# A change to a kernel

A Trainium2 kernel in Tile for eight cores. Each change is traced through the code before it is run; then its result is given, and at the end why.

## The kernel

This version passes the check below.

~~~python
import math
import ml_dtypes
import numpy as np
from concourse import bass, mybir
from concourse.kernels.custom_comms.operand import get_peer_info
from concourse.libnrt import ArmIdentity
F32 = mybir.dt.float32
BF16 = mybir.dt.bfloat16
ACT = mybir.ActivationFunctionType
ALU = mybir.AluOpType
AX = mybir.AxisListType
NCORES = 8
NH = 2
HB = 8
HT = 512
NJ = 4
NEG = -1.0e9
def input_shard_spec():
    ax = ("core_a", "core_b", "hbm")
    return {"x": (ax, None, None), "ctx_1024": (ax, None, None)}
def _consts():
    bf = ml_dtypes.bfloat16
    p = np.arange(128)
    ident = np.eye(128, dtype=np.float32)
    pool = np.zeros((128, 16), np.float32)
    pool[p, (p // 64) * 8 + (p % 64) // 8] = 1.0 / 64.0
    hm = np.zeros((128, 4), np.float32)
    hm[p, (p // 8) % 4] = 1.0
    ca = np.concatenate([ident, pool, hm], axis=1).astype(bf)
    lm = np.zeros((80, 8, 2, 64), np.float32)
    for k in range(64):
        lm[k, :, :, k] = 1.0
    for h in range(16):
        lm[64 + h, h // 2, h % 2, :] = 1.0
    cm = np.zeros((80, 8, 64), np.float32)
    q = np.arange(64)
    cm[:64] = np.where(q[:, None] > q[None, :], NEG, 0.0)[:, None, :]
    cb = np.concatenate([lm.reshape(80, 1024), cm.reshape(80, 512)], axis=1).astype(bf)
    ce = np.zeros((16, 8, 2, 64), np.float32)
    for e in range(16):
        ce[e, e // 2, e % 2, :] = 1.0
    return ca, cb, ce.reshape(16, 1024).astype(bf)
def kernel(tc, ins, outs):
    nc = tc.nc
    ins = {k: v[tuple(slice(None) for _ in v.shape)] for k, v in ins.items()}
    out = outs[0][:, :, :].flatten().rearrange("(r h j p d) -> r h p j d", r=NCORES, h=NH, j=NJ, p=128)
    ca_np, cb_np, ce_np = _consts()
    ca_d = nc.inline_tensor(ca_np, name="cst_a")
    cb_d = nc.inline_tensor(cb_np, name="cst_b")
    ce_d = nc.inline_tensor(ce_np, name="cst_e")
    from contextlib import ExitStack
    with ExitStack() as es:
        cp = es.enter_context(tc.tile_pool(name="const", bufs=1))
        wp = es.enter_context(tc.tile_pool(name="work", bufs=2))
        pp = es.enter_context(tc.tile_pool(name="psum", bufs=8, space=bass.MemoryType.PSUM))
        def ps(dtype=F32):
            return pp.tile([128, 512 if dtype == F32 else 1024], dtype, tag="ps", name="ps")
        def ct(shape, dtype, name):
            return cp.tile(shape, dtype, name=name)
        def wt(shape, dtype, name):
            return wp.tile(shape, dtype, name=name)
        xr = ins["x"].flatten().rearrange("(h j p d) -> h p j d", h=NH, j=NJ, p=128)
        cr = ins["ctx_1024"].flatten().rearrange("(h j p d) -> h p j d", h=NH, j=NJ, p=128)
        xin = [ct([128, NJ, 128], BF16, f"xin{h}") for h in range(NH)]
        cin = [ct([128, NJ, 128], BF16, f"cin{h}") for h in range(NH)]
        ca = ct([128, 148], BF16, "ca")
        cb = ct([80, 1536], BF16, "cb")
        ce = ct([16, 1024], BF16, "ce")
        wqkv = ct([128, 3072], BF16, "wqkv")
        wo = ct([128, 8, 128], BF16, "wo")
        xw = ct([128, 4, 128], BF16, "xw")
        we1 = ct([128, 16, 64], BF16, "we1")
        we3 = ct([128, 16, 64], BF16, "we3")
        we2 = ct([128, 8, 128], BF16, "we2")
        ws1 = ct([128, 128], BF16, "ws1")
        ws3 = ct([128, 128], BF16, "ws3")
        ws2 = ct([128, 128], BF16, "ws2")
        gw = ct([16, 128], BF16, "gw")
        gb = ct([128, 16], BF16, "gb")
        bo = ct([1, 128], BF16, "bo")
        b13 = ct([18, 128], BF16, "b13")
        b2a = ct([17, 128], BF16, "b2a")
        nc.sync.dma_start(xin[0][:], xr[0])
        nc.scalar.dma_start(ca[:], ca_d[:, :])
        nc.sync.dma_start(wqkv[:, 0:2048], ins["L0_attn_Wqkv"][:, 0:2048])
        nc.scalar.dma_start(cin[0][:], cr[0])
        nc.gpsimd.dma_start(xw[:, 1, :], ins["L0_xattn_Wk"][:, :])
        nc.gpsimd.dma_start(xw[:, 2, :], ins["L0_xattn_Wv"][:, :])
        nc.gpsimd.dma_start(xw[:, 0, :], ins["L0_xattn_Wq"][:, :])
        nc.gpsimd.dma_start(xw[:, 3, :], ins["L0_xattn_Wo"][:, :])
        nc.sync.dma_start(xin[1][:], xr[1])
        nc.sync.dma_start(wqkv[:, 2048:3072], ins["L0_attn_Wqkv"][:, 2048:3072])
        nc.sync.dma_start(cin[1][:], cr[1])
        nc.sync.dma_start(wo[:], ins["L0_attn_Wo"].rearrange("(h p) d -> p h d", p=128))
        nc.gpsimd.dma_start(cb[:], cb_d[:, :])
        nc.gpsimd.dma_start(bo[:], ins["L0_attn_bo"].rearrange("(o d) -> o d", o=1))
        nc.gpsimd.dma_start(gw[:], ins["L0_ffn_gate_w"][:, :])
        nc.gpsimd.dma_start(gb[:], ins["L0_ffn_gate_b"].rearrange("(o d) -> o d", o=1).broadcast_to([128, 16]))
        nc.sync.dma_start(we1[:], ins["L0_ffn_We1"].rearrange("e d i -> d e i"))
        nc.sync.dma_start(we3[:], ins["L0_ffn_We3"].rearrange("e d i -> d e i"))
        nc.sync.dma_start(we2[:], ins["L0_ffn_We2"].rearrange("(a b) i d -> (b i) a d", b=2))
        nc.gpsimd.dma_start(ce[:], ce_d[:, :])
        nc.sync.dma_start(ws1[:], ins["L0_ffn_ws1"][:, :])
        nc.sync.dma_start(ws3[:], ins["L0_ffn_ws3"][:, :])
        nc.sync.dma_start(ws2[:], ins["L0_ffn_ws2"][:, :])
        nc.gpsimd.dma_start(b13[0:8, :], ins["L0_ffn_be1"].rearrange("(a b) i -> a (b i)", b=2))
        nc.gpsimd.dma_start(b13[8:16, :], ins["L0_ffn_be3"].rearrange("(a b) i -> a (b i)", b=2))
        nc.gpsimd.dma_start(b13[16:17, :], ins["L0_ffn_bs1"].rearrange("(o d) -> o d", o=1))
        nc.gpsimd.dma_start(b13[17:18, :], ins["L0_ffn_bs3"].rearrange("(o d) -> o d", o=1))
        nc.gpsimd.dma_start(b2a[0:16, :], ins["L0_ffn_be2"][:, :])
        nc.gpsimd.dma_start(b2a[16:17, :], ins["L0_ffn_bs2"].rearrange("(o d) -> o d", o=1))
        ident = ca[:, 0:128]
        poolm = ca[:, 128:144]
        ones = ct([1, 128], BF16, "ones")
        nc.vector.memset(ones[:], 1.0)
        vaug = [ct([128, HB, 8, 18], BF16, f"vaug{h}") for h in range(NH)]
        vapad = [ct([128, 8, HB, 32], BF16, f"vapad{h}") for h in range(NH)]
        cta = [ct([17, HT], BF16, f"cta{h}") for h in range(NH)]
        for h in range(NH):
            nc.gpsimd.memset(vaug[h][:], 0.0)
            nc.gpsimd.memset(vaug[h][0:64, :, :, 8:9], 1.0)
            nc.gpsimd.memset(vaug[h][64:128, :, :, 17:18], 1.0)
            nc.gpsimd.memset(vapad[h][:], 0.0)
            nc.gpsimd.memset(cta[h][:], 1.0)
        wqT = ct([128, 8, 128], BF16, "wqT")
        wkT = ct([128, 8, 128], BF16, "wkT")
        xwT = ct([128, 4, 128], BF16, "xwT")
        gwT = ct([128, 16], BF16, "gwT")
        b13T = ct([128, 18], F32, "b13T")
        def wprep_x():
            t = ps(BF16)
            for k in range(4):
                nc.tensor.transpose(t[:, k * 128:(k + 1) * 128], xw[:, k, :], ident)
            nc.scalar.copy(xwT[:], t[:, 0:512].rearrange("p (a b) -> p a b", a=4))
        def wprep_a():
            for dst, off in ((wqT, 0), (wkT, 1024)):
                t = ps(BF16)
                for k in range(8):
                    nc.tensor.transpose(t[:, k * 128:(k + 1) * 128], wqkv[:, off + k * 128: off + (k + 1) * 128], ident)
                nc.scalar.copy(dst[:], t[:].rearrange("p (a b) -> p a b", a=8))
        def wprep_f():
            t = ps(BF16)
            nc.tensor.transpose(t[:, 0:16], gw[:], ident[0:16, 0:16])
            nc.tensor.transpose(t[:, 32:50], b13[:], ident[0:18, 0:18])
            nc.vector.tensor_copy(gwT[:], t[:, 0:16])
            nc.vector.tensor_copy(b13T[:], t[:, 32:50])
        def layernorm(src, name):
            st = wt([128, NJ, 6], F32, "st")
            mv = wt([128, NJ, 2], F32, "mv")
            for j in range(NJ):
                nc.vector.bn_stats(st[:, j, :], src[:, j, :])
            for j in range(NJ):
                nc.vector.bn_aggr(mv[:, j, :], st[:, j, :])
            lv = wt([128, NJ], F32, "lv")
            rs = wt([128, NJ], F32, "rs")
            ve = wt([128, NJ], F32, "ve")
            nc.vector.tensor_scalar(ve[:], mv[:, :, 1], 1e-5, None, op0=ALU.add)
            nc.scalar.activation(lv[:], ve[:], ACT.Ln)
            nc.scalar.activation(rs[:], lv[:], ACT.Exp, scale=-0.5)
            xn = wt([128, NJ, 128], BF16, name)
            for j in range(NJ):
                nc.vector.tensor_scalar(xn[:, j, :], src[:, j, :], mv[:, j, 0:1], rs[:, j:j + 1],
                                        op0=ALU.subtract, op1=ALU.mult)
            return xn
        def transpose4(xn, name, engine):
            t = ps(BF16)
            for j in range(NJ):
                nc.tensor.transpose(t[:, j * 128:(j + 1) * 128], xn[:, j, :], ident)
            o = wt([128, HT], BF16, name)
            if engine == "act":
                nc.scalar.copy(o[:], t[:, 0:512])
            else:
                nc.vector.tensor_copy(o[:], t[:, 0:512])
            return o
        S = [dict() for _ in range(NH)]
        def ctx_prep(h):
            cT = transpose4(cin[h], "ctxT", "act")
            kt = ps()
            nc.tensor.matmul(kt[:], lhsT=xwT[:, 1, :], rhs=cT[:], start=True, stop=True)
            ks = wt([128, HT], BF16, "ks")
            nc.scalar.copy(ks[:], kt[:])
            km = wt([128, HB, 4, 64], BF16, "km")
            for m in range(4):
                nc.gpsimd.tensor_scalar(km[:, :, m, :], ks[:].rearrange("p (b t) -> p b t", b=HB),
                                        ca[:, 144 + m:145 + m], None, op0=ALU.mult)
            for half in range(2):
                vp = ps()
                for bb in range(4):
                    b = half * 4 + bb
                    for h2 in range(2):
                        nc.tensor.matmul(vp[h2 * 64:(h2 + 1) * 64, bb * 128:(bb + 1) * 128],
                                         lhsT=cT[:, b * 64:(b + 1) * 64], rhs=xwT[:, 2, :], start=True, stop=True)
                for h2 in range(2):
                    src = vp[h2 * 64:(h2 + 1) * 64, :].rearrange("p (b c t d) -> p (b c) t d", b=4, c=8, t=2)[:, :, h2, :]
                    dst = vaug[h][h2 * 64:(h2 + 1) * 64, half * 4:half * 4 + 4, :, h2 * 9:h2 * 9 + 8].rearrange(
                        "p b c d -> p (b c) d")
                    nc.scalar.copy(dst, src)
            S[h]["km"] = km
        def attn(h):
            xn = layernorm(xin[h], "xn")
            xT = transpose4(xn, "xnT", "act")
            pt = ps()
            for j in range(NJ):
                nc.tensor.matmul(pt[:, j * 16:(j + 1) * 16], lhsT=xn[:, j, :], rhs=poolm, start=True, stop=True)
            P = wt([128, 64], BF16, "P")
            nc.vector.tensor_copy(P[:], pt[:, 0:64])
            ap_ = ps()
            for k in range(8):
                nc.tensor.matmul(ap_[:, k * 64:(k + 1) * 64], lhsT=wqkv[:, k * 128:(k + 1) * 128], rhs=P[:],
                                 start=True, stop=True)
            ag = wt([128, 8, 64], BF16, "ag")
            nc.vector.tensor_copy(ag[:], ap_[:].rearrange("p (a b) -> p a b", a=8))
            par = []
            for wi, (w, nm) in enumerate(((wkT, "pa"), (wqT, "ra"))):
                dst = wt([128, HB, 8, 2, 8], BF16, nm)
                banks = [ps(), ps()]
                for k in range(8):
                    for h2 in range(2):
                        nc.tensor.matmul(banks[h2][:, k * 64:(k + 1) * 64], lhsT=w[h2 * 64:(h2 + 1) * 64, k, :],
                                         rhs=ag[h2 * 64:(h2 + 1) * 64, k, :], start=True, stop=True)
                for h2 in range(2):
                    src = banks[h2][:].rearrange("p (k b i) -> p b k i", k=8, b=HB)
                    if h2 == 0:
                        nc.scalar.copy(dst[:, :, :, h2, :], src)
                    else:
                        nc.vector.tensor_copy(dst[:, :, :, h2, :], src)
                par.append(dst)
            pa, ra = par
            s1 = ps()
            for b in range(HB):
                nc.tensor.matmul(s1[:, b * 64:(b + 1) * 64], lhsT=pa[:, b].rearrange("p k t i -> p (k t i)"),
                                 rhs=xT[:, b * 64:(b + 1) * 64], start=True, stop=True)
            s2 = ps()
            for b in range(HB):
                j, b2 = b // 2, b % 2
                nc.tensor.matmul(s2[b2 * 64:(b2 + 1) * 64, j * 128:(j + 1) * 128], lhsT=xT[:, b * 64:(b + 1) * 64],
                                 rhs=ra[:, b].rearrange("p k t i -> p (k t i)"), start=True, stop=True)
            def softmax(s, n, m, nm):
                mx = wt([128, n], F32, nm + "m")
                v = s[:].rearrange("p (n m) -> p n m", n=n)
                nc.vector.tensor_reduce(mx[:], v, axis=AX.X, op=ALU.max)
                d = wt([128, n, m], F32, nm + "d")
                nc.vector.tensor_tensor(d[:], v, mx[:].unsqueeze(2).broadcast_to([128, n, m]), op=ALU.subtract)
                e = wt([128, n, m], BF16, nm + "e")
                nc.scalar.activation(e[:], d[:], ACT.Exp)
                sm = wt([128, n], F32, nm + "s")
                nc.vector.tensor_reduce(sm[:], e[:], axis=AX.X, op=ALU.add)
                rc = wt([128, n], F32, nm + "r")
                nc.vector.reciprocal(rc[:], sm[:])
                return e, rc
            e1, r1 = softmax(s1, 8, 64, "a")
            e2, r2 = softmax(s2, 64, 8, "b")
            p2 = wt([128, 64, 8], BF16, "p2")
            nc.vector.tensor_tensor(p2[:], e2[:], r2[:].unsqueeze(2).broadcast_to([128, 64, 8]), op=ALU.mult)
            def tr(src, nm):
                t = ps(BF16)
                for j in range(NJ):
                    nc.tensor.transpose(t[:, j * 128:(j + 1) * 128], src[:, j * 128:(j + 1) * 128], ident)
                o = wt([128, NJ, 128], BF16, nm)
                nc.scalar.copy(o[:], t[:, 0:512].rearrange("p (a b) -> p a b", a=NJ))
                return o
            p1T = tr(e1[:].rearrange("p n m -> p (n m)"), "p1T")
            p2T = tr(p2[:].rearrange("p n m -> p (n m)"), "p2T")
            ub = [ps(), ps()]
            for j in range(NJ):
                for b2 in range(2):
                    r = slice(b2 * 64, (b2 + 1) * 64)
                    nc.tensor.matmul(ub[b2][:, j * 128:(j + 1) * 128], lhsT=xn[r, j, :], rhs=p1T[r, j, :],
                                     start=True, stop=True)
            uT = wt([128, 16, NJ, 2, 8], BF16, "uT")
            for b2 in range(2):
                src = ub[b2][:].rearrange("p (j h i) -> p h j i", j=NJ, h=16)
                if b2 == 0:
                    nc.scalar.copy(uT[:, :, :, b2, :], src)
                else:
                    nc.vector.tensor_copy(uT[:, :, :, b2, :], src)
            va = ps()
            for hh in range(16):
                k, h2 = hh // 2, hh % 2
                nc.tensor.matmul(va[h2 * 64:(h2 + 1) * 64, k * 64:(k + 1) * 64],
                                 lhsT=wqkv[:, 2048 + hh * 64:2048 + (hh + 1) * 64],
                                 rhs=uT[:, hh].rearrange("p j t i -> p (j t i)"), start=True, stop=True)
            for h2 in range(2):
                r = slice(h2 * 64, (h2 + 1) * 64)
                for u in range(2):
                    src = va[r, :].rearrange("p (g u b i) -> p g u b i", g=4, u=2, b=HB)[:, :, u]
                    dst = vapad[h][r].rearrange("p (g u) b c -> p g u b c", u=2)[:, :, u, :, u * 16 + h2 * 8:u * 16 + h2 * 8 + 8]
                    if h2 == 0:
                        nc.scalar.copy(dst, src)
                    else:
                        nc.vector.tensor_copy(dst, src)
            ys = wt([128, HB, 128], BF16, "ys")
            for half in range(2):
                y = ps()
                for bb in range(4):
                    b = half * 4 + bb
                    for u in range(2):
                        for g in range(4):
                            nc.tensor.matmul(y[g * 32:(g + 1) * 32, bb * 128:(bb + 1) * 128],
                                             lhsT=vapad[h][:, 2 * g + u, b, :], rhs=wo[:, 2 * g + u, :],
                                             start=(u == 0), stop=(u == 1), tile_position=(0, 32 * g))
                nc.vector.tensor_tensor(ys[:, half * 4:half * 4 + 4, :], y[:].rearrange("p (b d) -> p b d", b=4),
                                        r1[:, half * 4:half * 4 + 4].unsqueeze(2).broadcast_to([128, 4, 128]), op=ALU.mult)
            ao = ps()
            nc.tensor.matmul(ao[:], lhsT=ones[:], rhs=bo[:].unsqueeze(1).broadcast_to([1, 4, 128]), start=True, stop=False,
                             skip_group_check=True)
            for b in range(HB):
                j, b2 = b // 2, b % 2
                nc.tensor.matmul(ao[b2 * 64:(b2 + 1) * 64, j * 128:(j + 1) * 128],
                                 lhsT=p2T[:, j, b2 * 64:(b2 + 1) * 64], rhs=ys[:, b, :], start=False, stop=True,
                                 skip_group_check=True)
            x1 = wt([128, NJ, 128], F32, "x1")
            nc.vector.tensor_tensor(x1[:], ao[:].rearrange("p (j d) -> p j d", j=NJ), xin[h][:], op=ALU.add)
            S[h]["x1"] = x1
        def xattn(h):
            x1, km = S[h]["x1"], S[h]["km"]
            xn = layernorm(x1, "xn")
            xT = transpose4(xn, "xnT", "act")
            qp = ps()
            nc.tensor.matmul(qp[:], lhsT=xwT[:, 0, :], rhs=xT[:], start=True, stop=True)
            qT = wt([128, HT], BF16, "qT")
            nc.scalar.copy(qT[:], qp[:])
            cmask = cb[:, 1024:1536]
            pts = []
            for quad in range(2):
                banks = [ps() for _ in range(4)]
                for g in range(4):
                    for u in range(2):
                        nc.tensor.matmul(banks[g][:, u * 256:(u + 1) * 256],
                                         lhsT=cb[:, (2 * g + u) * 128:(2 * g + u + 1) * 128],
                                         rhs=cmask[:, quad * 256:(quad + 1) * 256],
                                         start=(u == 0), stop=False, skip_group_check=True)
                for bb in range(4):
                    b = quad * 4 + bb
                    for u in range(2):
                        for g in range(4):
                            r = slice(32 * g, 32 * g + 32)
                            nc.tensor.matmul(banks[g][:, u * 256 + bb * 64:u * 256 + (bb + 1) * 64],
                                             lhsT=km[r, b, 2 * u:2 * u + 2, :].rearrange("p t k -> p (t k)"),
                                             rhs=qT[r, b * 64:(b + 1) * 64],
                                             start=False, stop=True, skip_group_check=True, tile_position=(32 * g, 0))
                p = wt([128, 4, 2, 4, 64], BF16, "pt")
                for g in range(4):
                    nc.scalar.activation(p[:, g].rearrange("p u b q -> p (u b q)"), banks[g][:], ACT.Exp,
                                         scale=1.0 / math.sqrt(8.0))
                pts.append(p)
            conc = wt([128, NJ, 128], BF16, "conc")
            for quad in range(2):
                av = ps()
                for bb in range(4):
                    b = quad * 4 + bb
                    jj, b2 = bb // 2, bb % 2
                    for k in range(8):
                        g, u = k // 2, k % 2
                        nc.tensor.matmul(av[b2 * 64:(b2 + 1) * 64, jj * 144 + k * 18:jj * 144 + (k + 1) * 18],
                                         lhsT=pts[quad][:, g, u, bb, :], rhs=vaug[h][:, b, k, :], start=True, stop=True)
                v = av[:, 0:288].rearrange("p (n c) -> p n c", c=9)
                rc = wt([128, 32], F32, "rcx")
                nc.vector.reciprocal(rc[:], v[:, :, 8])
                nc.vector.tensor_tensor(conc[:, quad * 2:quad * 2 + 2, :].rearrange("p j (h d) -> p (j h) d", d=8),
                                        v[:, :, 0:8], rc[:].unsqueeze(2).broadcast_to([128, 32, 8]), op=ALU.mult)
            cT = transpose4(conc, "concT", "act")
            xo = ps()
            for j in range(NJ):
                nc.tensor.matmul(xo[:, j * 128:(j + 1) * 128], lhsT=cT[:, j * 128:(j + 1) * 128], rhs=xwT[:, 3, :],
                                 start=True, stop=True)
            x2 = wt([128, NJ, 128], F32, "x2")
            nc.vector.tensor_tensor(x2[:], xo[:].rearrange("p (j d) -> p j d", j=NJ), x1[:], op=ALU.add)
            S[h]["x2"] = x2
        gbe = ct([128, 16], F32, "gbe")
        eps_i = ct([128, 16], F32, "eps_i")
        def gate_const():
            for e in range(16):
                nc.gpsimd.memset(eps_i[:, e:e + 1], -e * 2.0 ** -26)
            nc.gpsimd.tensor_tensor(gbe[:], gb[:], eps_i[:], op=ALU.add)
        def gate(h, xT):
            V = nc.vector
            gp = ps()
            for j in range(NJ):
                nc.tensor.matmul(gp[:, j * 16:(j + 1) * 16], lhsT=xT[:, j * 128:(j + 1) * 128], rhs=gwT[:],
                                 start=True, stop=True)
            g3 = gp[:, 0:64].rearrange("p (j e) -> p j e", e=16)
            mx = wt([128, NJ], F32, "gmx")
            V.tensor_reduce(mx[:], g3, axis=AX.X, op=ALU.max)
            d = wt([128, NJ, 16], F32, "gd")
            V.tensor_tensor(d[:], g3, mx[:].unsqueeze(2).broadcast_to([128, NJ, 16]), op=ALU.subtract)
            e = wt([128, NJ, 16], F32, "ge")
            nc.scalar.activation(e[:], d[:], ACT.Exp)
            sm = wt([128, NJ], F32, "gs")
            V.tensor_reduce(sm[:], e[:], axis=AX.X, op=ALU.add)
            rc = wt([128, NJ], F32, "gr")
            V.reciprocal(rc[:], sm[:])
            orig = wt([128, NJ, 16], F32, "gorig")
            V.tensor_tensor(orig[:], e[:], rc[:].unsqueeze(2).broadcast_to([128, NJ, 16]), op=ALU.mult)
            sc = wt([128, NJ, 16], F32, "gsc")
            V.tensor_tensor(sc[:], orig[:], gbe[:].unsqueeze(1).broadcast_to([128, NJ, 16]), op=ALU.add)
            s4 = sc[:].rearrange("p j (g c d) -> p (j g) c d", c=2, d=2)
            a, b = s4[:, :, :, 0], s4[:, :, :, 1]
            hi = wt([128, NJ * 4, 2], F32, "ghi")
            lo = wt([128, NJ * 4, 2], F32, "glo")
            V.tensor_tensor(hi[:], a, b, op=ALU.max)
            V.tensor_tensor(lo[:], a, b, op=ALU.min)
            t1 = wt([128, NJ * 4], F32, "gt1")
            t2 = wt([128, NJ * 4], F32, "gt2")
            t3 = wt([128, NJ * 4], F32, "gt3")
            V.tensor_tensor(t1[:], hi[:, :, 0], hi[:, :, 1], op=ALU.max)
            V.tensor_tensor(t2[:], hi[:, :, 0], hi[:, :, 1], op=ALU.min)
            V.tensor_tensor(t3[:], lo[:, :, 0], lo[:, :, 1], op=ALU.max)
            V.tensor_tensor(t2[:], t2[:], t3[:], op=ALU.max)
            gs = wt([128, NJ, 4], F32, "ggs")
            V.tensor_tensor(gs[:].rearrange("p j g -> p (j g)"), t1[:], t2[:], op=ALU.add)
            q4 = gs[:].rearrange("p j (c d) -> p j c d", d=2)
            ghi = wt([128, NJ, 2], F32, "gghi")
            glo = wt([128, NJ, 2], F32, "gglo")
            V.tensor_tensor(ghi[:], q4[:, :, :, 0], q4[:, :, :, 1], op=ALU.max)
            V.tensor_tensor(glo[:], q4[:, :, :, 0], q4[:, :, :, 1], op=ALU.min)
            u1 = wt([128, NJ], F32, "gu1")
            u2 = wt([128, NJ], F32, "gu2")
            V.tensor_tensor(u1[:], ghi[:, :, 0], ghi[:, :, 1], op=ALU.min)
            V.tensor_tensor(u2[:], glo[:, :, 0], glo[:, :, 1], op=ALU.max)
            V.tensor_tensor(u1[:], u1[:], u2[:], op=ALU.max)
            keep = wt([128, NJ, 4], F32, "gkeep")
            V.tensor_tensor(keep[:], gs[:], u1[:].unsqueeze(2).broadcast_to([128, NJ, 4]), op=ALU.is_ge)
            pen = wt([128, NJ * 4], F32, "gpen")
            V.tensor_scalar(pen[:], keep[:].rearrange("p j g -> p (j g)"), 1.0, 1.0e9, op0=ALU.subtract, op1=ALU.mult)
            ms = wt([128, NJ, 16], F32, "gms")
            V.tensor_tensor(ms[:].rearrange("p j (g c) -> p (j g) c", g=4), sc[:].rearrange("p j (g c) -> p (j g) c", g=4),
                            pen[:].unsqueeze(2).broadcast_to([128, NJ * 4, 4]), op=ALU.add)
            m1 = wt([128, NJ], F32, "gm1")
            V.tensor_reduce(m1[:], ms[:], axis=AX.X, op=ALU.max)
            g1 = wt([128, NJ, 16], F32, "gg1")
            V.tensor_tensor(g1[:], ms[:], m1[:].unsqueeze(2).broadcast_to([128, NJ, 16]), op=ALU.is_ge)
            m2s = wt([128, NJ, 16], F32, "gm2s")
            V.scalar_tensor_tensor(m2s[:].rearrange("p j e -> p (j e)"), g1[:].rearrange("p j e -> p (j e)"), -1.0e9,
                                   ms[:].rearrange("p j e -> p (j e)"), op0=ALU.mult, op1=ALU.add)
            m2 = wt([128, NJ], F32, "gm2")
            V.tensor_reduce(m2[:], m2s[:], axis=AX.X, op=ALU.max)
            sel = wt([128, NJ, 16], F32, "gsel")
            V.tensor_tensor(sel[:], ms[:], m2[:].unsqueeze(2).broadcast_to([128, NJ, 16]), op=ALU.is_ge)
            cmb = wt([128, NJ, 16], BF16, "gcmb")
            V.tensor_tensor(cmb[:], orig[:], sel[:], op=ALU.mult)
            t = ps(BF16)
            for j in range(NJ):
                nc.tensor.transpose(t[0:16, j * 128:(j + 1) * 128], cmb[:, j, :], ident)
            nc.vector.tensor_copy(cta[h][0:16, :], t[0:16, 0:512])
        def ffn(h):
            x2 = S[h]["x2"]
            xn = layernorm(x2, "xn")
            xT = transpose4(xn, "xnT", "act")
            gate(h, xT)
            ct_ = cta[h]
            y = ps()
            for j in range(NJ):
                nc.tensor.matmul(y[:, j * 128:(j + 1) * 128], lhsT=ct_[:, j * 128:(j + 1) * 128], rhs=b2a[:],
                                 start=(j == 0), stop=False, skip_group_check=True)
            for k in range(9):
                w1 = we1[:, 2 * k:2 * k + 2, :].rearrange("p a b -> p (a b)") if k < 8 else ws1[:]
                w3 = we3[:, 2 * k:2 * k + 2, :].rearrange("p a b -> p (a b)") if k < 8 else ws3[:]
                w2 = we2[:, k, :] if k < 8 else ws2[:]
                c1 = k if k < 8 else 16
                c3 = 8 + k if k < 8 else 17
                h1 = ps()
                nc.tensor.matmul(h1[:], lhsT=w1, rhs=xT[:], start=True, stop=True)
                h3 = ps()
                nc.tensor.matmul(h3[:], lhsT=w3, rhs=xT[:], start=True, stop=True)
                s = wp.tile([128, HT], BF16, name="silu", bufs=3)
                nc.scalar.activation(s[:], h1[:], ACT.Silu, bias=b13T[:, c1:c1 + 1])
                if k < 8:
                    cx = ps()
                    nc.tensor.matmul(cx[:], lhsT=ce[:, k * 128:(k + 1) * 128], rhs=ct_[0:16, :], start=True, stop=True)
                    cs = wp.tile([128, HT], BF16, name="cs", bufs=3)
                    nc.scalar.copy(cs[:], cx[:])
                    s2_ = wp.tile([128, HT], BF16, name="s2_", bufs=3)
                    nc.gpsimd.tensor_tensor(s2_[:], s[:], cs[:], op=ALU.mult)
                    s = s2_
                hh = wp.tile([128, HT], BF16, name="hh", bufs=3)
                nc.vector.scalar_tensor_tensor(hh[:], h3[:], b13T[:, c3:c3 + 1], s[:], op0=ALU.add, op1=ALU.mult)
                for j in range(NJ):
                    nc.tensor.matmul(y[:, j * 128:(j + 1) * 128], lhsT=hh[:, j * 128:(j + 1) * 128], rhs=w2,
                                     start=False, stop=(k == 8), skip_group_check=True)
            nc.vector.tensor_tensor(xo_[h][:], y[:].rearrange("p (j d) -> p j d", j=NJ), x2[:], op=ALU.add)
        xo_ = [ct([128, NJ, 128], BF16, f"xo{h}") for h in range(NH)]
        got = [[cp.tile([128, NJ, 128], BF16, name=f"got{h}_{r}") for r in range(1, NCORES)] for h in range(NH)]
        wprep_x()
        ctx_prep(0)
        wprep_a()
        attn(0)
        ctx_prep(1)
        attn(1)
        wprep_f()
        gate_const()
        xattn(0)
        xattn(1)
        groups = [list(range(NCORES))]
        by_rank = {a.logical: a for a in (ArmIdentity(k, n=128) for k in range(128))}
        with tc.collective(replica_groups=groups, shared_outs=[g[:] for gg in got for g in gg], sems=2) as cc:
            for h in range(NH):
                ffn(h)
                nc.sync.dma_start(out[0, h], xo_[h][:])
                for arm in tc.SwitchCoreId([mybir.EngineType.Pool, mybir.EngineType.SP], n=128):
                    r = arm.logical % 8
                    chip = [by_rank[arm.logical - r + k] for k in range(NCORES)]
                    if r:
                        peer = get_peer_info(arm.pa, chip[0].pa)
                        cc.remote_dma(got[h][r - 1][:], xo_[h][:], remote_sem=cc.sems[h],
                                      pid=peer.peer_pid, routing_id=peer.peer_routing_id, dma_engine_mask=peer.peer_dma_mask)
                    else:
                        total = sum(bin(get_peer_info(c.pa, arm.pa).peer_dma_mask).count("1") for c in chip[1:])
                        cc.wait_entry_barrier(synchronizes=[])
                        cc.wait_inc(cc.sems[h], total, acquire=[g[:] for g in got[h]])
                        for k in range(1, NCORES):
                            nc.sync.dma_start(out[k, h], got[h][k - 1][:])
~~~

## The check

Each version is built for the chip and then run in the instruction-level simulator with its race detector on. The run must end, and the outputs must be finite and agree with the reference within bounds. A version can fail by a data race, a semaphore race, a deadlock, NaN or inf, wrong values, a read of memory that it has not written, or a refusal by the build. The simulator fills memory that was never written with NaN and refuses most reads of bytes that still belong to an earlier tile. Tile gives a tile its slot at its first write; tiles of one tag take their slots in the order in which the code first writes them, while other ready work may be reordered; a deadlock over slots is found when the kernel is built.

## Change 1, to the kernel above

~~~diff
--- before.py
+++ after.py
@@ -82,33 +82,34 @@
         b2a = ct([17, 128], BF16, "b2a")
         nc.sync.dma_start(xin[0][:], xr[0])
         nc.scalar.dma_start(ca[:], ca_d[:, :])
-        nc.sync.dma_start(wqkv[:, 0:2048], ins["L0_attn_Wqkv"][:, 0:2048])
-        nc.scalar.dma_start(cin[0][:], cr[0])
+        nc.sync.dma_start(wqkv[:, 0:1024], ins["L0_attn_Wqkv"][:, 0:1024])
+        nc.scalar.dma_start(wqkv[:, 1024:2048], ins["L0_attn_Wqkv"][:, 1024:2048])
+        nc.sync.dma_start(xin[1][:], xr[1])
+        nc.sync.dma_start(wqkv[:, 2048:3072], ins["L0_attn_Wqkv"][:, 2048:3072])
+        nc.sync.dma_start(wo[:], ins["L0_attn_Wo"].rearrange("(h p) d -> p h d", p=128))
+        nc.gpsimd.dma_start(bo[:], ins["L0_attn_bo"].rearrange("(o d) -> o d", o=1))
         nc.gpsimd.dma_start(xw[:, 1, :], ins["L0_xattn_Wk"][:, :])
         nc.gpsimd.dma_start(xw[:, 2, :], ins["L0_xattn_Wv"][:, :])
         nc.gpsimd.dma_start(xw[:, 0, :], ins["L0_xattn_Wq"][:, :])
         nc.gpsimd.dma_start(xw[:, 3, :], ins["L0_xattn_Wo"][:, :])
-        nc.sync.dma_start(xin[1][:], xr[1])
-        nc.sync.dma_start(wqkv[:, 2048:3072], ins["L0_attn_Wqkv"][:, 2048:3072])
+        nc.sync.dma_start(cin[0][:], cr[0])
         nc.sync.dma_start(cin[1][:], cr[1])
-        nc.sync.dma_start(wo[:], ins["L0_attn_Wo"].rearrange("(h p) d -> p h d", p=128))
-        nc.gpsimd.dma_start(cb[:], cb_d[:, :])
-        nc.gpsimd.dma_start(bo[:], ins["L0_attn_bo"].rearrange("(o d) -> o d", o=1))
-        nc.gpsimd.dma_start(gw[:], ins["L0_ffn_gate_w"][:, :])
-        nc.gpsimd.dma_start(gb[:], ins["L0_ffn_gate_b"].rearrange("(o d) -> o d", o=1).broadcast_to([128, 16]))
+        nc.sync.dma_start(cb[:], cb_d[:, :])
         nc.sync.dma_start(we1[:], ins["L0_ffn_We1"].rearrange("e d i -> d e i"))
         nc.sync.dma_start(we3[:], ins["L0_ffn_We3"].rearrange("e d i -> d e i"))
         nc.sync.dma_start(we2[:], ins["L0_ffn_We2"].rearrange("(a b) i d -> (b i) a d", b=2))
-        nc.gpsimd.dma_start(ce[:], ce_d[:, :])
         nc.sync.dma_start(ws1[:], ins["L0_ffn_ws1"][:, :])
         nc.sync.dma_start(ws3[:], ins["L0_ffn_ws3"][:, :])
         nc.sync.dma_start(ws2[:], ins["L0_ffn_ws2"][:, :])
-        nc.gpsimd.dma_start(b13[0:8, :], ins["L0_ffn_be1"].rearrange("(a b) i -> a (b i)", b=2))
-        nc.gpsimd.dma_start(b13[8:16, :], ins["L0_ffn_be3"].rearrange("(a b) i -> a (b i)", b=2))
-        nc.gpsimd.dma_start(b13[16:17, :], ins["L0_ffn_bs1"].rearrange("(o d) -> o d", o=1))
-        nc.gpsimd.dma_start(b13[17:18, :], ins["L0_ffn_bs3"].rearrange("(o d) -> o d", o=1))
-        nc.gpsimd.dma_start(b2a[0:16, :], ins["L0_ffn_be2"][:, :])
-        nc.gpsimd.dma_start(b2a[16:17, :], ins["L0_ffn_bs2"].rearrange("(o d) -> o d", o=1))
+        nc.sync.dma_start(gw[:], ins["L0_ffn_gate_w"][:, :])
+        nc.sync.dma_start(gb[:], ins["L0_ffn_gate_b"].rearrange("(o d) -> o d", o=1).broadcast_to([128, 16]))
+        nc.sync.dma_start(ce[:], ce_d[:, :])
+        nc.sync.dma_start(b13[0:8, :], ins["L0_ffn_be1"].rearrange("(a b) i -> a (b i)", b=2))
+        nc.sync.dma_start(b13[8:16, :], ins["L0_ffn_be3"].rearrange("(a b) i -> a (b i)", b=2))
+        nc.sync.dma_start(b13[16:17, :], ins["L0_ffn_bs1"].rearrange("(o d) -> o d", o=1))
+        nc.sync.dma_start(b13[17:18, :], ins["L0_ffn_bs3"].rearrange("(o d) -> o d", o=1))
+        nc.sync.dma_start(b2a[0:16, :], ins["L0_ffn_be2"][:, :])
+        nc.sync.dma_start(b2a[16:17, :], ins["L0_ffn_bs2"].rearrange("(o d) -> o d", o=1))
         ident = ca[:, 0:128]
         poolm = ca[:, 128:144]
         ones = ct([1, 128], BF16, "ones")
@@ -151,12 +152,8 @@
                 nc.vector.bn_stats(st[:, j, :], src[:, j, :])
             for j in range(NJ):
                 nc.vector.bn_aggr(mv[:, j, :], st[:, j, :])
-            lv = wt([128, NJ], F32, "lv")
             rs = wt([128, NJ], F32, "rs")
-            ve = wt([128, NJ], F32, "ve")
-            nc.vector.tensor_scalar(ve[:], mv[:, :, 1], 1e-5, None, op0=ALU.add)
-            nc.scalar.activation(lv[:], ve[:], ACT.Ln)
-            nc.scalar.activation(rs[:], lv[:], ACT.Exp, scale=-0.5)
+            nc.gpsimd.tensor_scalar(rs[:], mv[:, :, 1], 1e-5, -0.5, op0=ALU.add, op1=ALU.pow)
             xn = wt([128, NJ, 128], BF16, name)
             for j in range(NJ):
                 nc.vector.tensor_scalar(xn[:, j, :], src[:, j, :], mv[:, j, 0:1], rs[:, j:j + 1],
@@ -198,18 +195,21 @@
             S[h]["km"] = km
         def attn(h):
             xn = layernorm(xin[h], "xn")
+            yield
             xT = transpose4(xn, "xnT", "act")
             pt = ps()
             for j in range(NJ):
                 nc.tensor.matmul(pt[:, j * 16:(j + 1) * 16], lhsT=xn[:, j, :], rhs=poolm, start=True, stop=True)
             P = wt([128, 64], BF16, "P")
             nc.vector.tensor_copy(P[:], pt[:, 0:64])
+            yield
             ap_ = ps()
             for k in range(8):
                 nc.tensor.matmul(ap_[:, k * 64:(k + 1) * 64], lhsT=wqkv[:, k * 128:(k + 1) * 128], rhs=P[:],
                                  start=True, stop=True)
             ag = wt([128, 8, 64], BF16, "ag")
             nc.vector.tensor_copy(ag[:], ap_[:].rearrange("p (a b) -> p a b", a=8))
+            yield
             par = []
             for wi, (w, nm) in enumerate(((wkT, "pa"), (wqT, "ra"))):
                 dst = wt([128, HB, 8, 2, 8], BF16, nm)
@@ -226,6 +226,7 @@
                         nc.vector.tensor_copy(dst[:, :, :, h2, :], src)
                 par.append(dst)
             pa, ra = par
+            yield
             s1 = ps()
             for b in range(HB):
                 nc.tensor.matmul(s1[:, b * 64:(b + 1) * 64], lhsT=pa[:, b].rearrange("p k t i -> p (k t i)"),
@@ -235,6 +236,7 @@
                 j, b2 = b // 2, b % 2
                 nc.tensor.matmul(s2[b2 * 64:(b2 + 1) * 64, j * 128:(j + 1) * 128], lhsT=xT[:, b * 64:(b + 1) * 64],
                                  rhs=ra[:, b].rearrange("p k t i -> p (k t i)"), start=True, stop=True)
+            yield
             def softmax(s, n, m, nm):
                 mx = wt([128, n], F32, nm + "m")
                 v = s[:].rearrange("p (n m) -> p n m", n=n)
@@ -252,6 +254,7 @@
             e2, r2 = softmax(s2, 64, 8, "b")
             p2 = wt([128, 64, 8], BF16, "p2")
             nc.vector.tensor_tensor(p2[:], e2[:], r2[:].unsqueeze(2).broadcast_to([128, 64, 8]), op=ALU.mult)
+            yield
             def tr(src, nm):
                 t = ps(BF16)
                 for j in range(NJ):
@@ -261,6 +264,7 @@
                 return o
             p1T = tr(e1[:].rearrange("p n m -> p (n m)"), "p1T")
             p2T = tr(p2[:].rearrange("p n m -> p (n m)"), "p2T")
+            yield
             ub = [ps(), ps()]
             for j in range(NJ):
                 for b2 in range(2):
@@ -274,6 +278,7 @@
                     nc.scalar.copy(uT[:, :, :, b2, :], src)
                 else:
                     nc.vector.tensor_copy(uT[:, :, :, b2, :], src)
+            yield
             va = ps()
             for hh in range(16):
                 k, h2 = hh // 2, hh % 2
@@ -289,6 +294,7 @@
                         nc.scalar.copy(dst, src)
                     else:
                         nc.vector.tensor_copy(dst, src)
+            yield
             ys = wt([128, HB, 128], BF16, "ys")
             for half in range(2):
                 y = ps()
@@ -301,6 +307,7 @@
                                              start=(u == 0), stop=(u == 1), tile_position=(0, 32 * g))
                 nc.vector.tensor_tensor(ys[:, half * 4:half * 4 + 4, :], y[:].rearrange("p (b d) -> p b d", b=4),
                                         r1[:, half * 4:half * 4 + 4].unsqueeze(2).broadcast_to([128, 4, 128]), op=ALU.mult)
+            yield
             ao = ps()
             nc.tensor.matmul(ao[:], lhsT=ones[:], rhs=bo[:].unsqueeze(1).broadcast_to([1, 4, 128]), start=True, stop=False,
                              skip_group_check=True)
@@ -315,11 +322,14 @@
         def xattn(h):
             x1, km = S[h]["x1"], S[h]["km"]
             xn = layernorm(x1, "xn")
+            yield
             xT = transpose4(xn, "xnT", "act")
+            yield
             qp = ps()
             nc.tensor.matmul(qp[:], lhsT=xwT[:, 0, :], rhs=xT[:], start=True, stop=True)
             qT = wt([128, HT], BF16, "qT")
             nc.scalar.copy(qT[:], qp[:])
+            yield
             cmask = cb[:, 1024:1536]
             pts = []
             for quad in range(2):
@@ -339,11 +349,13 @@
                                              lhsT=km[r, b, 2 * u:2 * u + 2, :].rearrange("p t k -> p (t k)"),
                                              rhs=qT[r, b * 64:(b + 1) * 64],
                                              start=False, stop=True, skip_group_check=True, tile_position=(32 * g, 0))
+                yield
                 p = wt([128, 4, 2, 4, 64], BF16, "pt")
                 for g in range(4):
                     nc.scalar.activation(p[:, g].rearrange("p u b q -> p (u b q)"), banks[g][:], ACT.Exp,
                                          scale=1.0 / math.sqrt(8.0))
                 pts.append(p)
+            yield
             conc = wt([128, NJ, 128], BF16, "conc")
             for quad in range(2):
                 av = ps()
@@ -359,7 +371,9 @@
                 nc.vector.reciprocal(rc[:], v[:, :, 8])
                 nc.vector.tensor_tensor(conc[:, quad * 2:quad * 2 + 2, :].rearrange("p j (h d) -> p (j h) d", d=8),
                                         v[:, :, 0:8], rc[:].unsqueeze(2).broadcast_to([128, 32, 8]), op=ALU.mult)
+            yield
             cT = transpose4(conc, "concT", "act")
+            yield
             xo = ps()
             for j in range(NJ):
                 nc.tensor.matmul(xo[:, j * 128:(j + 1) * 128], lhsT=cT[:, j * 128:(j + 1) * 128], rhs=xwT[:, 3, :],
@@ -382,10 +396,17 @@
             g3 = gp[:, 0:64].rearrange("p (j e) -> p j e", e=16)
             mx = wt([128, NJ], F32, "gmx")
             V.tensor_reduce(mx[:], g3, axis=AX.X, op=ALU.max)
+            yield
             d = wt([128, NJ, 16], F32, "gd")
             V.tensor_tensor(d[:], g3, mx[:].unsqueeze(2).broadcast_to([128, NJ, 16]), op=ALU.subtract)
+            th = wt([128, NJ, 16], F32, "gth")
+            nc.scalar.activation(th[:], d[:], ACT.Tanh, scale=0.5)
+            yield
+            rd = wt([128, NJ, 16], F32, "grd")
+            V.tensor_scalar(rd[:], th[:], -1.0, 1.0, op0=ALU.mult, op1=ALU.add)
+            V.reciprocal(rd[:], rd[:])
             e = wt([128, NJ, 16], F32, "ge")
-            nc.scalar.activation(e[:], d[:], ACT.Exp)
+            V.scalar_tensor_tensor(e[:], th[:], 1.0, rd[:], op0=ALU.add, op1=ALU.mult)
             sm = wt([128, NJ], F32, "gs")
             V.tensor_reduce(sm[:], e[:], axis=AX.X, op=ALU.add)
             rc = wt([128, NJ], F32, "gr")
@@ -394,6 +415,7 @@
             V.tensor_tensor(orig[:], e[:], rc[:].unsqueeze(2).broadcast_to([128, NJ, 16]), op=ALU.mult)
             sc = wt([128, NJ, 16], F32, "gsc")
             V.tensor_tensor(sc[:], orig[:], gbe[:].unsqueeze(1).broadcast_to([128, NJ, 16]), op=ALU.add)
+            yield
             s4 = sc[:].rearrange("p j (g c d) -> p (j g) c d", c=2, d=2)
             a, b = s4[:, :, :, 0], s4[:, :, :, 1]
             hi = wt([128, NJ * 4, 2], F32, "ghi")
@@ -409,6 +431,7 @@
             V.tensor_tensor(t2[:], t2[:], t3[:], op=ALU.max)
             gs = wt([128, NJ, 4], F32, "ggs")
             V.tensor_tensor(gs[:].rearrange("p j g -> p (j g)"), t1[:], t2[:], op=ALU.add)
+            yield
             q4 = gs[:].rearrange("p j (c d) -> p j c d", d=2)
             ghi = wt([128, NJ, 2], F32, "gghi")
             glo = wt([128, NJ, 2], F32, "gglo")
@@ -426,6 +449,7 @@
             ms = wt([128, NJ, 16], F32, "gms")
             V.tensor_tensor(ms[:].rearrange("p j (g c) -> p (j g) c", g=4), sc[:].rearrange("p j (g c) -> p (j g) c", g=4),
                             pen[:].unsqueeze(2).broadcast_to([128, NJ * 4, 4]), op=ALU.add)
+            yield
             m1 = wt([128, NJ], F32, "gm1")
             V.tensor_reduce(m1[:], ms[:], axis=AX.X, op=ALU.max)
             g1 = wt([128, NJ, 16], F32, "gg1")
@@ -437,8 +461,10 @@
             V.tensor_reduce(m2[:], m2s[:], axis=AX.X, op=ALU.max)
             sel = wt([128, NJ, 16], F32, "gsel")
             V.tensor_tensor(sel[:], ms[:], m2[:].unsqueeze(2).broadcast_to([128, NJ, 16]), op=ALU.is_ge)
+            yield
             cmb = wt([128, NJ, 16], BF16, "gcmb")
             V.tensor_tensor(cmb[:], orig[:], sel[:], op=ALU.mult)
+            yield
             t = ps(BF16)
             for j in range(NJ):
                 nc.tensor.transpose(t[0:16, j * 128:(j + 1) * 128], cmb[:, j, :], ident)
@@ -446,9 +472,11 @@
         def ffn(h):
             x2 = S[h]["x2"]
             xn = layernorm(x2, "xn")
+            yield
             xT = transpose4(xn, "xnT", "act")
-            gate(h, xT)
+            yield from gate(h, xT)
             ct_ = cta[h]
+            yield
             y = ps()
             for j in range(NJ):
                 nc.tensor.matmul(y[:, j * 128:(j + 1) * 128], lhsT=ct_[:, j * 128:(j + 1) * 128], rhs=b2a[:],
@@ -465,48 +493,76 @@
                 nc.tensor.matmul(h3[:], lhsT=w3, rhs=xT[:], start=True, stop=True)
                 s = wp.tile([128, HT], BF16, name="silu", bufs=3)
                 nc.scalar.activation(s[:], h1[:], ACT.Silu, bias=b13T[:, c1:c1 + 1])
+                hh = wp.tile([128, HT], BF16, name="hh", bufs=3)
                 if k < 8:
                     cx = ps()
                     nc.tensor.matmul(cx[:], lhsT=ce[:, k * 128:(k + 1) * 128], rhs=ct_[0:16, :], start=True, stop=True)
                     cs = wp.tile([128, HT], BF16, name="cs", bufs=3)
                     nc.scalar.copy(cs[:], cx[:])
-                    s2_ = wp.tile([128, HT], BF16, name="s2_", bufs=3)
-                    nc.gpsimd.tensor_tensor(s2_[:], s[:], cs[:], op=ALU.mult)
-                    s = s2_
-                hh = wp.tile([128, HT], BF16, name="hh", bufs=3)
-                nc.vector.scalar_tensor_tensor(hh[:], h3[:], b13T[:, c3:c3 + 1], s[:], op0=ALU.add, op1=ALU.mult)
+                    g3 = wp.tile([128, HT], BF16, name="g3", bufs=3)
+                    nc.vector.scalar_tensor_tensor(g3[:], h3[:], b13T[:, c3:c3 + 1], cs[:], op0=ALU.add, op1=ALU.mult)
+                    eng = nc.gpsimd if k % 2 == 0 else nc.vector
+                    eng.tensor_tensor(hh[:], g3[:], s[:], op=ALU.mult)
+                else:
+                    nc.vector.scalar_tensor_tensor(hh[:], h3[:], b13T[:, c3:c3 + 1], s[:], op0=ALU.add, op1=ALU.mult)
+                yield
                 for j in range(NJ):
                     nc.tensor.matmul(y[:, j * 128:(j + 1) * 128], lhsT=hh[:, j * 128:(j + 1) * 128], rhs=w2,
                                      start=False, stop=(k == 8), skip_group_check=True)
             nc.vector.tensor_tensor(xo_[h][:], y[:].rearrange("p (j d) -> p j d", j=NJ), x2[:], op=ALU.add)
         xo_ = [ct([128, NJ, 128], BF16, f"xo{h}") for h in range(NH)]
         got = [[cp.tile([128, NJ, 128], BF16, name=f"got{h}_{r}") for r in range(1, NCORES)] for h in range(NH)]
+        def run(lag, a, b):
+            live = [a, b]
+            n = 0
+            while live:
+                for g in list(live):
+                    if g is b and n < lag and a in live:
+                        continue
+                    if next(g, live) is live:
+                        live.remove(g)
+                n += 1
+        def front(h):
+            yield from attn(h)
+            yield from xattn(h)
+        def pre():
+            wprep_a()
+            yield
+            wprep_x()
+            for h in range(NH):
+                yield
+                ctx_prep(h)
+            wprep_f()
+            gate_const()
+            yield
+        groups = [list(range(NCORES))]
+        by_rank = {a.logical: a for a in (ArmIdentity(k, n=128) for k in range(128))}
+        wprep_a()
+        g0, g1 = attn(0), attn(1)
+        run(3, g0, g1)
         wprep_x()
         ctx_prep(0)
-        wprep_a()
-        attn(0)
         ctx_prep(1)
-        attn(1)
         wprep_f()
         gate_const()
-        xattn(0)
-        xattn(1)
-        groups = [list(range(NCORES))]
-        by_rank = {a.logical: a for a in (ArmIdentity(k, n=128) for k in range(128))}
+        run(3, xattn(0), xattn(1))
+        def send(cc, h):
+            nc.sync.dma_start(out[0, h], xo_[h][:])
+            for arm in tc.SwitchCoreId([mybir.EngineType.Pool, mybir.EngineType.SP], n=128):
+                r = arm.logical % 8
+                chip = [by_rank[arm.logical - r + k] for k in range(NCORES)]
+                if r:
+                    peer = get_peer_info(arm.pa, chip[0].pa)
+                    cc.remote_dma(got[h][r - 1][:], xo_[h][:], remote_sem=cc.sems[h],
+                                  pid=peer.peer_pid, routing_id=peer.peer_routing_id, dma_engine_mask=peer.peer_dma_mask)
+                else:
+                    total = sum(bin(get_peer_info(c.pa, arm.pa).peer_dma_mask).count("1") for c in chip[1:])
+                    cc.wait_entry_barrier(synchronizes=[])
+                    cc.wait_inc(cc.sems[h], total, acquire=[g[:] for g in got[h]])
+                    for k in range(1, NCORES):
+                        nc.sync.dma_start(out[k, h], got[h][k - 1][:])
         with tc.collective(replica_groups=groups, shared_outs=[g[:] for gg in got for g in gg], sems=2) as cc:
-            for h in range(NH):
-                ffn(h)
-                nc.sync.dma_start(out[0, h], xo_[h][:])
-                for arm in tc.SwitchCoreId([mybir.EngineType.Pool, mybir.EngineType.SP], n=128):
-                    r = arm.logical % 8
-                    chip = [by_rank[arm.logical - r + k] for k in range(NCORES)]
-                    if r:
-                        peer = get_peer_info(arm.pa, chip[0].pa)
-                        cc.remote_dma(got[h][r - 1][:], xo_[h][:], remote_sem=cc.sems[h],
-                                      pid=peer.peer_pid, routing_id=peer.peer_routing_id, dma_engine_mask=peer.peer_dma_mask)
-                    else:
-                        total = sum(bin(get_peer_info(c.pa, arm.pa).peer_dma_mask).count("1") for c in chip[1:])
-                        cc.wait_entry_barrier(synchronizes=[])
-                        cc.wait_inc(cc.sems[h], total, acquire=[g[:] for g in got[h]])
-                        for k in range(1, NCORES):
-                            nc.sync.dma_start(out[k, h], got[h][k - 1][:])
+            def tail(h):
+                yield from ffn(h)
+                send(cc, h)
+            run(6, tail(0), tail(1))
~~~

### Trace

1. The diff in order.
   - Loads: `wqkv[:, 0:2048]` becomes two DMAs (sync and scalar). `cin[0]`, `cb`, `gw`, `gb`, `ce`, `b13` and `b2a` move to sync; `bo` and `xw` stay on gpsimd.
   - `layernorm`: tags `lv`, `ve` go; `rs` comes from one gpsimd add/pow.
   - `attn`, `xattn`, `gate`, `ffn` become generators with `yield`; tags (`work`, bufs=2) and `ps` (8 banks) are now used by two halves at once.
   - `gate`: Exp becomes Tanh plus reciprocal, new tags `gth`, `grd`.
   - `ffn`: `s2_` goes, `g3` comes; `hh` is written on Pool or VectorE.
   - Driver: `run(lag, a, b)`; `wprep_a` and `attn` move ahead of `wprep_x` and `ctx_prep`; `send` runs at the end of each `tail`.

2. Loads. Does any byte lose its writer? `wqkv` columns 0:1024, 1024:2048 and 2048:3072 cover 3072. `b13` rows 0:8, 8:16, 16, 17 cover 18; `b2a` rows 0:16 and 16 cover 17. `cin`, `cb`, `gw`, `gb`, `ce`, `bo` are each loaded once, all before compute in the code, so tile tracking gives each reader its wait.

3. Is the sync queue legal for the moved loads? The Trainium skill's DMA page says that a cast needs the GpSimd queue. `cb` and `ce` are bf16 constants into bf16 tiles. For `gw`, `gb`, `b13`, `b2a` the DRAM dtype is not printed; `xin`, `wqkv`, `wo`, `we1` already go by sync into BF16 tiles, so those inputs are bf16, which makes bf16 likely for the biases too. This stays a small residue. The broadcast `gb` repeats only its source, and 128 rows stay far below 65,535 descriptors.

4. `nc.gpsimd.tensor_scalar(rs[:], mv[:, :, 1], 1e-5, -0.5, op0=ALU.add, op1=ALU.pow)`: both operands are SBUF F32, [128, 4], the input with step 2. GpSimd lacks PSUM, which neither operand uses. Variance is not negative, so the base is at least 1e-5 up to rounding and the power is finite. Whether Pool accepts `pow` the Trainium skill does not say; the line is the natural inverse square root. Neighbours: `bn_aggr` on VectorE before, VectorE normalise after, both ordered by tracked accesses to `mv` and `rs`.

5. The driver. `next(g, live) is live` uses the list as its sentinel, and generators yield None, so exhaustion alone matches. With lag 3, trips 0, 1, 2 run only a; b starts at trip 3. When a ends, `a in live` is false and b goes on alone. Both finish before `run` returns. `front` and `pre` are never called.

6. `attn` slots. Segments: (1) layernorm, (2) xT, pt, (3) ap_, (4) four banks in two pairs, (5) s1, s2, (6) softmax, (7) transposes, (8) ub, (9) va, (10) y, (11) ao. Can two halves need more than two slots of one tag? `xn`, `xnT`, `ar`, `ae`, `p2T`, `ys`, `x1` are each written once per half, so two in total. PSUM across a yield: only `s1`, `s2`, two banks per half. At trip 4, a holds s1, s2 while b's segment 2 takes two: four. At trip 7, a's `ub` takes two, then b takes its pair, which it holds while a's `va` takes one at trip 8. Eight suffice.

7. `xattn` writes two `pt` tiles per half with bufs=2: does b wait on a slot that a frees only later? Trips: 3 is a quad 0 banks and b layernorm; 4 is a first `pt` and quad 1 banks; 5 is a second `pt` and b `qT`; 6 is a `av`, which reads both `pt`, and b quad 0 banks; 7 is a `concT` and b's first `pt`. Both of a's tiles have their last readers in the code before b's first write. Banks: at trip 4 the first four are read by Exp before b's `xnT` transpose; at trip 6 a's two `av` precede b's four, six at most; at trip 7 a's `concT` makes five with b's four, since the readers of `av` are earlier. No cycle over slots arises. `rcx` twice per half is consumed at once. `km` has two tiles, both written by `ctx_prep` before `xattn`.

8. Gate arithmetic. d ≤ 0, th = tanh(d/2) lies in [-1, 0], so `rd` = 1 - th lies in [1, 2]; its reciprocal is finite. (th + 1)/(1 - th) equals exp(d). At the maximum d = 0, e = 1, so the sum is at least 1. Does cancellation in th + 1 hurt? The absolute error is a few 1e-7, relevant only to close ties between experts; a flipped near-tie would touch few tokens. The in-place `V.reciprocal(rd[:], rd[:])` has identical access patterns. `gp` stays in its bank across one yield, one per half.

9. `ffn`. h3 is the only PSUM input of `scalar_tensor_tensor(g3...)`, with `cs` in SBUF. `eng.tensor_tensor(hh[:], g3[:], s[:])` has SBUF operands alone, legal on Pool for even k. k = 8 keeps the old form. (h3 + b)·c·silu is the same product regrouped.
   - Slots: `hh` of a and of b each wait over one yield; a reads its old one before writing the next, so at most two, within bufs=3. `silu`, `cs`, `g3` end within their segment.
   - Banks: two `y`, plus h1, h3, cx gives five; the next trio's slots free by readers already issued. The slots come from a free pool, since the old `y` outlived 26 later `ps` tiles.
   - The first `y` matmul starts with `start=(j == 0)`, clearing its bank's bits; the other columns overwrite. b's `y` is another bank, so its clear cannot touch a's partial sum, as the Trainium skill's PSUM page bounds the zero region to one bank.

10. `send`. With lag 6, tail(0) has nineteen segments and ends at trip 18 when b has run twelve; `send(cc, 0)` is then issued whole, with no yield inside its arms. Can core 0, whose Pool or SP waits there, block peers? Peers need their own `xo_[0]` and the entry barrier; none waits on core 0's half 1. b's later Pool products simply queue behind the block. The block allocates no pool tile, so b's held slots matter not. `cc.sems[0]` and `cc.sems[1]` stay separate, with unchanged totals and `acquire` lists.

11. Space: `lv`, `ve` leave, `gth`, `grd` add 2·2·256 bytes, `g3` replaces `s2_` at equal size; growth is under 1 KiB.

12. Nothing found closes as a fault. The residues are `pow` on Pool and the unprinted dtypes in step 3, both of which would be a build refusal. The riskiest new access is the second half's `pt` write over the first half's slots, closed by `lhsT=pts[quad][:, g, u, bb, :]` coming one trip earlier. The forecast is a pass.

Verdict before the run: it passes the check (chance of passing: 80 in 100).

### Result

The version was refused by the build.

~~~text
AssertionError: tensor_scalar on nc.gpsimd: op0=add and op1=pow must each be one of bypass, add, subtract, mult, max, min, is_equal, is_gt, is_ge, is_le, is_lt, the Pool engine's TENSOR_SCALAR op set (neuron-cc: NCC_IXCG966 "Instruction engine check failed (Pool)"; a bit-vector op pair is a Vector-engine-only form there, NCC_IBIR766). not_equal and the bit-vector ops run on nc.vector.tensor_scalar; divide, pow, mod and abs_max on neither engine's tensor_scalar
~~~

## Trying a fix

The build refuses a `tensor_scalar` on `nc.gpsimd` with `op0=add` and `op1=pow`. The only such line is in `layernorm`: `nc.gpsimd.tensor_scalar(rs[:], mv[:, :, 1], 1e-5, -0.5, op0=ALU.add, op1=ALU.pow)`, which the change put in place of the add, `ACT.Ln` and `ACT.Exp`. The first call, in `attn(0)`, already reaches it. Step 4 left this legality open. The message allows `add` on Pool but allows `pow` on neither engine's `tensor_scalar`, so moving the line to `nc.vector` would fail too. A repair has to supply (variance + 1e-5)^-0.5 from other instructions. The add can stay on Pool; exp(-0.5 * ln(v)) on ScalarE replaces the power, as in the passing kernel. This needs `ve` and `lv` back. No other printed line uses `ALU.pow`.

~~~diff
--- before.py
+++ after.py
@@ -154,5 +154,9 @@
                 nc.vector.bn_aggr(mv[:, j, :], st[:, j, :])
             rs = wt([128, NJ], F32, "rs")
-            nc.gpsimd.tensor_scalar(rs[:], mv[:, :, 1], 1e-5, -0.5, op0=ALU.add, op1=ALU.pow)
+            lv = wt([128, NJ], F32, "lv")
+            ve = wt([128, NJ], F32, "ve")
+            nc.gpsimd.tensor_scalar(ve[:], mv[:, :, 1], 1e-5, None, op0=ALU.add)
+            nc.scalar.activation(lv[:], ve[:], ACT.Ln)
+            nc.scalar.activation(rs[:], lv[:], ACT.Exp, scale=-0.5)
             xn = wt([128, NJ, 128], BF16, name)
             for j in range(NJ):
~~~

Only `add` remains on Pool, which the message lists, and the Ln and Exp pair stood in the passing kernel. `lv` and `ve` are written and read inside one generator segment, so two slots each suffice and add 128 bytes per partition. The refusal came early, so it may have hidden a later fault in the interleaved slots, the moved loads or the Tanh gate; the trace of those looks sound, and near ties between experts stay the main numeric risk. Chance of passing: 86 in 100.

The patched version passed the check.

The run confirms that the build accepts Pool's `add` and the `ACT.Ln`, `ACT.Exp` pair under the interleaved halves, and that values stay within bounds; it was not run on a chip. No later fault showed in the slots, moved loads or Tanh gate. The patch cures the fault for the check. It gives up one part of the change: the inverse square root without ScalarE, and the removal of tags `lv` and `ve`.

## Why change 1 failed

The rule that decides the case is the builder's: each op of a Pool `tensor_scalar` has to belong to a fixed set, whatever the operands hold. It is checked when the instruction is built, so no schedule, slot or value plays a part. Before the change, a VectorE `tensor_scalar` in `layernorm` did only the add of this expression, and ScalarE's `ACT.Ln` and `ACT.Exp` supplied the power, so no `tensor_scalar` carried it.

On a chip. The build refuses this version, so no program exists and nothing reaches a chip.

The trace in hindsight. Step 4 went wrong. It quoted the right line and left the legality of `pow` on Pool open, then let it through because "the line is the natural inverse square root". Naturalness is no evidence of legality. It tested memory, dtype and finiteness, but not the op pair. Step 12 did name `pow` on Pool as a residue and a build refusal, yet ranked the `pt` slots as the riskiest access and forecast a pass.

The printed code gave a hint, not the rule: the passing kernel used only `ALU.mult` in its Pool `tensor_scalar`, and took the power through `ACT.Ln` and `ACT.Exp`, so this form had no precedent there. The op set itself is a builder rule, printed first in the message.

Step 10 leaves open what waits in `send`: `cc.wait_inc` by default executes nothing and holds no engine. Its count is waited for by the later `out[k, h]` DMAs on the sync queue, which read the `acquire` buffers. Step 3's dtype residue raised no refusal in the patched version, which keeps those sync loads.

To carry over. When a change moves arithmetic to a Pool `tensor_scalar`, check op0 and op1 each against the set that the message lists; `pow` is outside it for both engines' `tensor_scalar`, while `add` alone on Pool, with the power taken by `ACT.Ln` and `ACT.Exp`, was accepted here.
